# A change to a kernel

A Trainium2 kernel in raw Bass. Each change is traced through the code before it is run; then its result is given, and at the end why.

## The inputs

From the reference program:

~~~python
kernel_name = 'mk_vit_tower_cls_d1_tok_img768_r4_34ed23'
~~~

The reference program's inputs, by name, type and shape:

~~~text
x: float32 [16, 128, 128, 3]
cls_tok: float32 [1, 1, 192]
L0_tok_W: float32 [768, 192]
L0_tok_b: float32 [192]
L0_attn_Wq: float32 [12, 192, 16]
L0_attn_Wk: float32 [12, 192, 16]
L0_attn_Wv: float32 [12, 192, 16]
L0_attn_bq: float32 [12, 16]
L0_attn_bk: float32 [12, 16]
L0_attn_bv: float32 [12, 16]
L0_attn_Wo: float32 [192, 192]
L0_attn_bo: float32 [192]
L0_ffn_slot_params: float32 [192, 8, 4]
L0_ffn_scale: float32 []
L0_ffn_W_down: float32 [8, 192, 24]
L0_ffn_b_down: float32 [8, 24]
L0_ffn_W_up: float32 [8, 24, 192]
L0_ffn_b_up: float32 [8, 192]
~~~

## The kernel

This version passes the check below. Parts that the changes do not touch are left out, as marked.

~~~python
from contextlib import ExitStack
import concourse.bass as bass
from concourse import mybir
F32 = mybir.dt.float32
BF16 = mybir.dt.bfloat16
ALU = mybir.AluOpType
ACT = mybir.ActivationFunctionType
AX = mybir.AxisListType
B, NPATCH, D, PIX = 16, 64, 192, 768
HEADS, HD = 12, 16
TOK = NPATCH + 1
EXPERTS, SLOTS, HID = 8, 4, 24
NS = EXPERTS * SLOTS
PAIRS = B // 2
KC = 2
DC = D // KC
PC = PIX // 128
HC = HEADS // KC
HP = HEADS // 2
HPC = HP // KC
VW = 2 * HD + 2
QW = 32
NG = EXPERTS // 4
GROUPS = B // 4
EARLY_IMAGES = B - 4
ACT_HEADS = 3
SM_SCALE = HD ** -0.5
LN_EPS = 1e-5
L2_EPS = 1e-6
MASKED = -1e30
FIELDS_A = [("cls", D), ("btok", D), ("bo", D), ("bv", D), ("bq", KC), ("bk", KC), ("scale", 1)]
FIELDS_B = [("wq", KC * D), ("wk", KC * D), ("wv", KC * D)]
FIELDS_C = [("wo", KC * D), ("slots", KC * NS), ("wdown", KC * EXPERTS * QW), ("wup", NG * D), ("bdown", NG), ("bup", D)]
def width(fields):
    return sum(n for _, n in fields)
def offsets(fields):
    at, out = 0, {}
    for name, n in fields:
        out[name] = (at, n)
        at += n
    return out
def vit_tower_kernel(nc, xt, wtok, pack_a, pack_b, pack_c, out_tok, out_cls):
    with ExitStack() as ctx:
        def sb(name, shape, dt=F32):
            return ctx.enter_context(nc.sbuf_tensor(name, shape, dt))
        def sem(name):
            return ctx.enter_context(nc.semaphore(name))
        ident = sb("ident", [128, 128])
# ... lines 49 to 54 left out
        powers = sb("powers", [128, 3])
        halves = sb("halves", [DC, KC, SLOTS])
        wt = sb("wt", [128, PC, D])
        pa = sb("pa", [128, width(FIELDS_A)])
        pb = sb("pb", [DC, width(FIELDS_B)])
        pc = sb("pc", [128, width(FIELDS_C)])
        def field(name):
            for tile, fields in ((pa, FIELDS_A), (pb, FIELDS_B), (pc, FIELDS_C)):
                if name in offsets(fields):
                    a, n = offsets(fields)[name]
                    return tile[:, a:a + n]
        cls_in, b_tok, b_o, b_v = field("cls"), field("btok"), field("bo"), field("bv")
        b_q, b_k, slot_scale = field("bq"), field("bk"), field("scale")
        w_q = field("wq").rearrange("p (k n) -> p k n", k=KC)
        w_k = field("wk").rearrange("p (k n) -> p k n", k=KC)
# ... lines 70 to 104 left out
        xn_last = sb("xn_last", [128, D])
# ... lines 106 to 139 left out
        cc_sum = sb("cc_sum", [64, 1])
        cc_inv = sb("cc_inv", [64, 1])
        cc = sb("cc", [64, 4, NS])
        cls_comb_t = sb("cls_comb_t", [128, GROUPS, B])
        cls_out = sb("cls_out", [B, D])
        idle = sb("idle", [128, 2 * 128], BF16)
        table = sb("table", [128, 1])
        bank = [ctx.enter_context(nc.psum_tensor(f"bank{i}", [128, 512], F32)) for i in (4, 5, 6, 7)]
        s_ps = ctx.enter_context(nc.psum_tensor("s_ps", [128, KC, 512], F32))
        pt_ps = ctx.enter_context(nc.psum_tensor("pt_ps", [128, 2, 512], F32))
        qx_ps, kl_ps, vm_ps, o_ps = bank
        cls_ps = pt_ps[:, 0, :]
        cls_end_ps = s_ps[:, 1, :]
        tok_first_ps, tok_second_ps = vm_ps, s_ps[:, 0, :]
        hid_ps = s_ps[:, 0, :]
        ys_bank = [s_ps[:, 1, :], pt_ps[:, 0, :], pt_ps[:, 1, :], vm_ps]
        y_bank = [o_ps, pt_ps[:, 0, :], pt_ps[:, 1, :]]
        yc_ps = s_ps[:, 1, :]
        last_context_ps = pt_ps[:, 0, :]
        in_next, in_a, in_b, in_c = (sem(n) for n in ("in_next", "in_a", "in_b", "in_c"))
        in_first, in_wt = [sem("in_first_0"), sem("in_first_1")], [sem("in_wt_0"), sem("in_wt_1")]
        const_a, hidden_zero, slot_step, cls_step = (sem(n) for n in ("const_a", "hidden_zero", "slot_step", "cls_step"))
        idle_ready, cls_values, cls_bo, cls_xn_col, slot_inv_ready = (sem(n) for n in (
            "idle_ready", "cls_values", "cls_bo", "cls_xn_col", "slot_inv_ready"))
        (tok_done, ln1t_done, qk_done, v_done, s_done, pta_done, ptb_done, pv_done, ot_done, wo_done, xnt_done,
         ll_done, dc_done, xx_done) = (sem(n) for n in (
             "tok_done", "ln1t_done", "qk_done", "v_done", "s_done", "pta_done", "ptb_done", "pv_done", "ot_done",
             "wo_done", "xnt_done", "ll_done", "dc_done", "xx_done"))
        (h_ready, hbo_ready, ln1_step, ln1t_ready, q_ready, k_ready, km_act_ready, km_dve_ready, v_ready, smax_ready, ssub_ready,
         probs_ready, pta_ready, ptb_ready, pinv_ready, ctx_ready, ctxt_ready, h1_ready, ln2_step, xnt_ready,
         cmax_ready, cexp_ready, cinv_ready, comb_ready, dmax_ready, dexp_ready, dinv_ready, disp_ready,
         dcls_ready, dispt_ready, combt_ready, slots_ready) = (sem(n) for n in (
# ... lines 172 to 175 left out
             "comb_ready", "dmax_ready", "dexp_ready", "dinv_ready", "disp_ready", "dcls_ready", "dispt_ready",
             "combt_ready", "slots_ready"))
        passed = sem("passed")
        hid_done, hid_ready, ys_done, ys_ready, y_done, y_ready, yc_done, yc_ready, out_sp, out_act = (sem(n) for n in (
            "hid_done", "hid_ready", "ys_done", "ys_ready", "y_done", "y_ready", "yc_done", "yc_ready",
            "out_sp", "out_act"))
        SLOT_STEPS = 10
        WAIT_INPUTS, WAIT_EMBEDDING, WAIT_NORM1, WAIT_KEYS, WAIT_NORM2, WAIT_SOFTMAX, WAIT_GELU, WAIT_BIAS = (
            12, 0, 8, 0, 13, 0, 12, 6)
        IDENT, POWERS, HEAD_MASK, CAUSAL, CLS_HEADS, SLOT_MASK, CONSTANTS = 2, 5, 8, 12, 15, 18, 23
        LN1_STEPS, LN2_STEPS = 5, 7
        names = ("stats mean var_eps rstd ln ln_turned ln_t v_ps v v_heads v_turned v_t wo_ps h".split()
                 + [f"norm2_{i}" for i in range(1, LN2_STEPS)]
                 + "xn xn_turned xn_t logits max exp inv comb comb_turned comb_t".split())
        CLS = {name: i + 1 for i, name in enumerate(names)}
        def has(eng, s, n):
            if not isinstance(n, int) or n > 0:
                eng.wait_ge(s, n)
        def settled(eng):
            eng.sem_inc(passed, 1)
        def capped(n):
            return min(n, PAIRS) if isinstance(n, int) else n
        def all_slots(eng, run):
            def peeled(first, end):
                for t in range(first, end):
                    run(t, lambda k: 0 <= t + k < PAIRS)
            peeled(1, 2)
            with eng.Fori(2, PAIRS - 2) as t:
                run(t, lambda k: True)
            peeled(PAIRS - 2, PAIRS - 1)
        PC_PARTS = [slice(0, PC // 2), slice(PC // 2, PC)]
        block = ctx.enter_context(nc.Block())
        @block.sync
        def _(sp):
            for i, part in enumerate(PC_PARTS):
                sp.dma_start(wt[:, part, :], wtok[:, part, :]).then_inc(in_wt[i], 16)
            sp.dma_start(xt_next[:, :, :], xt[1]).then_inc(in_next, 16)
            sp.dma_start(pb[:, :], pack_b).then_inc(in_b, 16)
            sp.dma_start(pc[:, :], pack_c).then_inc(in_c, 16)
            with sp.Fori(2, PAIRS) as p:
                sp.wait_ge(tok_done, p)
                sp.dma_start(xt_next[:, :, :], xt[p]).then_inc(in_next, 16)
            for first, end in ((0, 3), (3, PAIRS - 2), (PAIRS - 1, PAIRS)):
                sp.wait_ge(y_ready, end)
                sp.dma_start(out_tok[:, first:end, :], h_all[:, first:end, :]).then_inc(out_sp, 16)
            sp.wait_ge(yc_ready, 1)
            sp.dma_start(out_cls, cls_out[:, :]).then_inc(out_sp, 16)
            sp.wait_ge(out_sp, 16 * 4)
        @block.gpsimd
        def _(pool):
            made = [0]
            def then(instruction):
                made[0] += 1
                instruction.then_inc(const_a, 1)
                pool.wait_ge(const_a, made[0])
            def keep(tile, compare, fill, base, pattern, channel):
                then(pool.affine_select(out=tile, in_=tile, compare_op=compare, fill=fill, base=base,
                                        pattern=pattern, channel_multiplier=channel))
# ... lines 234 to 257 left out
            def power(dst, src, exponents, step, n):
                pool.wait_ge(step, n)
                pool.tensor_tensor(dst, src, exponents, ALU.pow).then_inc(step, 1)
            def norm1_power(p):
                power(ln1_rstd[:, 1:2], ln1_rstd[:, 0:1], powers[:, 0:1], ln1_step, LN1_STEPS * p + 3)
            def residual(p):
                pool.wait_ge(h_ready, p + 1)
                pool.tensor_tensor(h_all[:, p, :], h_tok[:, :], b_o, ALU.add).then_inc(hbo_ready, 1)
            def norm2_powers(p):
                power(ln2_s[:, 2:4], ln2_s[:, 0:2], powers[:, 1:3], ln2_step, LN2_STEPS * p + 3)
            def cls_share(p):
                pool.wait_ge(disp_ready, p + 1)
                has(pool, xx_done, p)
                settled(pool)
                pool.tensor_scalar(disp_cls[:, :], ident[0:64, 0:64], disp[:, 128:129], None,
                                   ALU.mult).then_inc(dcls_ready, 1)
            def slot(t, there):
                norm2_powers(t - 1)
                if there(2):
                    norm1_power(t + 2)
                    residual(t + 2)
                cls_share(t - 1)
            pool.wait_ge(in_a, 16)
            norm1_power(0)
            power(c_rstd[:, 1:2], c_rstd[:, 0:1], powers[0:64, 0:1], cls_step, CLS["var_eps"])
            residual(0)
            norm1_power(1)
            residual(1)
            late_masks()
            power(slot_ss[:, :, :], slot_ss[:, :, :], halves[:, :, :], slot_step, 6)
            power(c2_s[:, 2:4], c2_s[:, 0:2], powers[0:64, 1:3], cls_step, CLS["norm2_3"])
            norm1_power(2)
# ... lines 290 to 296 left out
        def _(pe):
            mm, tr = pe.matmul, pe.transpose
            def two_transposes(dst, src, rows):
                for kc in range(KC):
                    last = tr(dst[0:DC, kc * rows:(kc + 1) * rows], src[0:rows, kc * DC:(kc + 1) * DC],
                              ident[0:rows, 0:rows])
                return last
            def two_chunks(dst, lhs, rhs, first=True):
                for kc in range(KC):
                    last = mm(dst, lhs(kc), rhs(kc), start=first and kc == 0, stop=kc == KC - 1)
                return last
            def keep_clock(n, bank):
                for _ in range(n):
                    mm(bank[:, 0:2 * 128], idle[:, 0:128], idle[:, :], start=True, stop=True)
            def cls_part(result):
                if result == "ln_turned":
                    pe.wait_ge(cls_step, CLS["ln"])
                    two_transposes(cls_ps, cls_ln, 64).then_inc(cls_step, 1)
                if result == "v_ps":
                    pe.wait_ge(cls_step, CLS["ln_t"])
                    two_chunks(cls_ps[0:64, 0:D], lambda k: cls_ln_t[:, k, :], lambda k: w_v[:, k, :])\
                        .then_inc(cls_step, 1)
                if result == "v_turned":
                    pe.wait_ge(cls_step, CLS["v_heads"])
                    two_transposes(cls_ps, cls_v, 64).then_inc(cls_step, 1)
                if result == "wo_ps":
                    pe.wait_ge(in_c, 16)
                    pe.wait_ge(cls_step, CLS["v_t"])
                    two_chunks(cls_ps[0:64, 0:D], lambda k: cls_v_t[:, k, :], lambda k: w_o[:, k, :])\
                        .then_inc(cls_step, 1)
                if result == "xn_turned":
                    pe.wait_ge(cls_step, CLS["xn"])
                    pe.wait_ge(q_ready, 2)
                    two_transposes(qx_ps, cls_xn, 64).then_inc(cls_step, 1)
                if result == "logits":
                    two_chunks(cls_end_ps[0:64, 0:NS], lambda k: cls_xn_t[:, k, :], lambda k: slot_dirs[:, k, 0, :])\
                        .then_inc(cls_step, 1)
                if result == "comb_turned":
                    pe.wait_ge(cls_step, CLS["comb"])
                    tr(cls_end_ps[:, 0:64], cc[:, :, :].rearrange("p b s -> p (b s)"), ident[0:64, 0:64])\
                        .then_inc(cls_step, 1)
            def queries_and_keys(p):
                pe.wait_ge(ln1t_ready, p + 1)
                has(pe, combt_ready, p - 2)
                has(pe, dispt_ready, p - 2)
                has(pe, ctxt_ready, p - 1)
                for m in range(KC):
                    q_rhs = lambda k: ln1_t[:, k, :, 1:TOK]
                    k_rhs = lambda k: ln1_t[:, k, :, :]
                    two_chunks(qx_ps[0:DC, m * 128:(m + 1) * 128], lambda k: w_q[:, k, m * DC:(m + 1) * DC], q_rhs)
                    last = two_chunks(kl_ps[0:DC, m * 2 * TOK:(m + 1) * 2 * TOK],
                                      lambda k: w_k[:, k, m * DC:(m + 1) * DC], k_rhs)
                last.then_inc(qk_done, 1)
            def embedding(p, bank, first=False):
                if not first:
                    pe.wait_ge(in_next, 16 * p)
                has(pe, slots_ready, p - 3)
                has(pe, v_ready, p - 1)
                x = xt_first if first else xt_next
                for c in range(PC):
                    for i, part in enumerate(PC_PARTS):
                        if first and c == part.start:
                            pe.wait_ge(in_wt[i], 16)
                            pe.wait_ge(in_first[i], 16)
                    last = mm(bank[:, 0:D], x[:, c, :], wt[:, c, :], start=c == 0, stop=c == PC - 1)
                last.then_inc(tok_done, 1)
            def values(p):
                has(pe, h_ready, capped(p + 2))
                two_chunks(vm_ps[0:64, 0:D], lambda k: ln1_t[:, k, 0, 1:TOK], lambda k: w_v[:, k, :])
                two_chunks(vm_ps[64:128, 0:D], lambda k: ln1_t[:, k, 1, 1:TOK], lambda k: w_v[:, k, :])\
                    .then_inc(v_done, 1)
            def scores(p, m, early):
                if m == 0:
                    if early and p == 0:
                        pe.wait_ge(const_a, CAUSAL)
                    pe.wait_ge(q_ready, p + 1)
                    pe.wait_ge(km_act_ready, p + 1)
                    pe.wait_ge(km_dve_ready, p + 1)
                has(pe, ssub_ready, KC * (p - 1) + m + 1)
                dst = s_ps[:, m, 0:HC * TOK]
                mm(dst, ident_b[:, :], causal[:, :, :].rearrange("p h j -> p (h j)"), start=True, stop=False,
                   skip_group_check=True)
                for b in range(2):
                    last = mm(s_ps[64 * b:64 * b + 64, m, 0:HC * TOK], q_t[:, m, 64 * b:64 * b + 64],
                              k_heads[:, m, b, :, :].rearrange("d h j -> d (h j)"), start=False, stop=True,
                              skip_group_check=True)
                last.then_inc(s_done, 1)
# ... lines 384 to 409 left out
            def turn_context(p, bank):
                pe.wait_ge(ctx_ready, p + 1)
                if bank is not last_context_ps:
                    has(pe, cexp_ready, p)
                    has(pe, dexp_ready, p)
                two_transposes(bank, ctx_n, 128).then_inc(ot_done, 1)
            def turn_norm1(p):
                pe.wait_ge(ln1_step, LN1_STEPS * (p + 1))
                has(pe, ctx_ready, p - 1)
                two_transposes(o_ps, ln1, 128).then_inc(ln1t_done, 1)
            def projection(p):
                pe.wait_ge(ctxt_ready, p + 1)
                has(pe, ln1t_ready, capped(p + 3))
                two_chunks(o_ps[:, 0:D], lambda k: ctx_t[:, k, :], lambda k: w_o[:, k, :]).then_inc(wo_done, 1)
            def turn_norm2(p, tokens):
                pe.wait_ge(ln2_step, LN2_STEPS * (p + 1))
                has(pe, q_ready, capped(p + 3))
                two_transposes(qx_ps, tokens, 128).then_inc(xnt_done, 1)
            def logits(p, early):
                pe.wait_ge(xnt_ready, p + 1)
                has(pe, k_ready, capped(p + 3))
                if early and p == 0:
                    pe.wait_ge(cls_xn_col, 1)
                    pe.wait_ge(const_a, SLOT_MASK)
                    pe.wait_ge(slot_step, SLOT_STEPS)
                two_chunks(kl_ps[:, 0:NS], lambda k: xn_t[:, k, 0:128], lambda k: slot_dirs[:, k, 0, :])
                mm(kl_ps[0:64, 64:64 + 129], ident_b[0:64, 0:64], slot_mask[:, :], start=True, stop=False)
                two_chunks(kl_ps[0:64, 64:64 + 129],
                           lambda k: slot_dirs[:, k, :, :].rearrange("p b s -> p (b s)"),
                           lambda k: xn_t[:, k, :], first=False).then_inc(ll_done, 1)
            def turn_weights(p):
                pe.wait_ge(disp_ready, p + 1)
                pe.wait_ge(comb_ready, p + 1)
                settled(pe)
                tr(qx_ps[:, 128:256], comb[:, :, :, :].rearrange("p c b s -> p (c b s)"), ident[:, :])
                tr(qx_ps[:, 0:64], disp[:, 0:128], ident[0:64, 0:64]).then_inc(dc_done, 1)
            def slot_inputs(p, tokens):
                pe.wait_ge(dispt_ready, p + 1)
                pe.wait_ge(dcls_ready, p + 1)
                has(pe, v_ready, capped(p + 3))
                for kc in range(KC):
                    mm(vm_ps[0:DC, kc * 64:(kc + 1) * 64], tokens[:, kc * DC:(kc + 1) * DC], disp_t[:, :],
                       start=True, stop=False)
                    last = mm(vm_ps[0:DC, kc * 64:(kc + 1) * 64], cls_xn[:, kc * DC:(kc + 1) * DC],
                              disp_cls[:, :], start=False, stop=True)
                last.then_inc(xx_done, 1)
# ... lines 456 to 480 left out
            def hidden_units(images):
                for n in range(EXPERTS):
                    g, j = divmod(n, 4)
                    at = g * 64 + images.start * SLOTS
                    last = two_chunks(hid_ps[32 * j:32 * j + 32, at:at + len(images) * SLOTS],
                                      lambda k: w_down[:, k, n, :],
                                      lambda k: slots_t[:, k, images.start:images.stop, n * SLOTS:(n + 1) * SLOTS])
                last.then_inc(hid_done, 1)
            def slot_outputs(c):
                for g in range(NG):
                    if c == GROUPS - 1:
                        pe.wait_ge(hid_ready, EXPERTS + 4 * (g + 1))
                    last = mm(ys_bank[c][:, 0:D],
                              hidden[:, g, 4 * c:4 * c + 4, :, :].rearrange("p b e s -> p (b e s)"),
                              w_up[:, g, :], start=g == 0, stop=g == NG - 1)
                last.then_inc(ys_done, 1)
            def token_outputs(p):
                pe.wait_ge(combt_ready, p + 1)
                if p == 0:
                    pe.wait_ge(h1_ready, PAIRS)
                pe.wait_ge(ys_ready, max(p // 2 + 1, min(p + 1, len(y_bank))))
                has(pe, y_ready, p + 1 - len(y_bank))
                half = slice(64 * (p % 2), 64 * (p % 2) + 64)
                mm(y_bank[p % 3][:, 0:D], comb_t[half, p, :], y_slots[half, p // 2, :], start=True, stop=True)\
                    .then_inc(y_done, 1)
            def cls_outputs(c):
                pe.wait_ge(ys_ready, c + 1)
                last = mm(yc_ps[0:B, 0:D], cls_comb_t[:, c, :], y_slots[:, c, :], start=c == 0, stop=c == GROUPS - 1)
                if c == GROUPS - 1:
                    last.then_inc(yc_done, 1)
            pe.wait_ge(idle_ready, 1)
            keep_clock(WAIT_INPUTS, vm_ps)
            embedding(0, tok_first_ps, True)
            embedding(1, tok_second_ps)
            pe.wait_ge(const_a, IDENT)
            turn_norm1(0)
            cls_part("ln_turned")
            keep_clock(WAIT_NORM1, qx_ps)
            pe.wait_ge(cls_step, CLS["ln_t"])
            pe.wait_ge(in_b, 16)
            queries_and_keys(0)
            cls_part("v_ps")
            values(0)
            turn_norm1(1)
            cls_part("v_turned")
            pe.wait_ge(q_ready, 1)
            pe.wait_ge(k_ready, 1)
            queries_and_keys(1)
            scores(0, 0, True)
            scores(0, 1, True)
            cls_part("wo_ps")
            embedding(2, vm_ps)
            pe.wait_ge(cls_bo, 1)
            turn_probs(0)
            context(0, True)
# ... lines 536 to 549 left out
            keep_clock(WAIT_SOFTMAX, vm_ps)
            context(PAIRS - 1, True)
            turn_norm2(PAIRS - 2, xn)
            turn_context(PAIRS - 1, last_context_ps)
            logits(PAIRS - 2, True)
            projection(PAIRS - 1)
            turn_weights(PAIRS - 2)
            cls_part("comb_turned")
            pe.wait_ge(cls_step, CLS["comb_t"])
            pe.wait_ge(hid_ready, EXPERTS)
            slot_outputs(0)
            slot_outputs(1)
            slot_inputs(PAIRS - 2, xn)
            pe.wait_ge(combt_ready, PAIRS - 1)
            turn_norm2(PAIRS - 1, xn_last)
            slot_outputs(2)
            logits(PAIRS - 1, True)
            for p in range(3):
                token_outputs(p)
            cls_outputs(0)
            turn_weights(PAIRS - 1)
            for p in range(3, EARLY_IMAGES // 2):
                token_outputs(p)
# ... lines 573 to 584 left out
        def _(dve):
# ... lines 586 to 593 left out
            def cls_statistics():
                dve.bn_stats(c_bn[:, :], cls_in[0:64]).then_inc(cls_step, 1)
                dve.wait_ge(cls_step, CLS["stats"])
                dve.bn_aggr(c_mv[:, :], c_bn[:, :]).then_inc(cls_step, 1)
                dve.wait_ge(cls_step, CLS["mean"])
                dve.tensor_scalar(c_rstd[:, 0:1], c_mv[:, 1:2], LN_EPS, None, ALU.add).then_inc(cls_step, 1)
            def cls_norm():
                dve.wait_ge(cls_step, CLS["rstd"])
                dve.tensor_scalar(cls_ln[:, :], cls_in[0:64], c_mv[:, 0:1], c_rstd[:, 1:2], ALU.subtract, ALU.mult)\
                   .then_inc(cls_step, 1)
            def cls_value():
                dve.wait_ge(cls_step, CLS["v_ps"])
                dve.tensor_tensor(cls_v[:, :], cls_ps[0:64, 0:D], b_v[0:64], ALU.add).then_inc(cls_step, 1)
                dve.wait_ge(cls_step, CLS["v"])
                dve.tensor_copy(cls_v_heads[:, :, 0:2 * HD], cls_v[0:HEADS].rearrange("h (p w) -> h p w", p=HP))\
                   .then_inc(cls_step, 1)
                dve.wait_ge(cls_step, CLS["v_heads"])
                dve.wait_ge(const_a, CLS_HEADS)
                dve.tensor_tensor(cls_v_heads[:, :, 0:2 * HD], cls_v_heads[:, :, 0:2 * HD],
                                  cls_head_mask[:, :, 0:2 * HD], ALU.mult)
                dve.tensor_copy(cls_v_heads[:, :, 2 * HD:VW], cls_head_mask[:, :, 2 * HD:VW])\
                   .then_inc(cls_values, 1)
# ... lines 616 to 624 left out
            def norm2_scaled(mv, s, src, dst, step, base):
                dve.wait_ge(step, base + 4)
                dve.tensor_scalar(s[:, 4:5], s[:, 2:3], L2_EPS, s[:, 3:4], ALU.mult, ALU.add).then_inc(step, 1)
                dve.wait_ge(step, base + 5)
                dve.reciprocal(s[:, 5:6], s[:, 4:5]).then_inc(step, 1)
                dve.wait_ge(step, base + 6)
                dve.tensor_scalar(dst, src, mv[:, 0:1], s[:, 5:6], ALU.subtract, ALU.mult).then_inc(step, 1)
            def cls_output():
                dve.wait_ge(cls_step, CLS["wo_ps"])
                dve.tensor_tensor(cls_h[:, :], cls_ps[0:64, 0:D], b_o[0:64], ALU.add).then_inc(cls_bo, 1)
                dve.wait_ge(cls_bo, 1)
                dve.tensor_tensor(cls_h[:, :], cls_h[:, :], cls_in[0:64], ALU.add).then_inc(cls_step, 1)
                dve.wait_ge(cls_step, CLS["h"])
                norm2_variance(c2_bn, c2_mv, c2_s, cls_h[:, :], cls_step, CLS["h"])
            def cls_norm2():
                norm2_scaled(c2_mv, c2_s, cls_h[:, :], cls_xn[:, :], cls_step, CLS["h"])
            def cls_largest_logit():
                dve.wait_ge(cls_step, CLS["logits"])
                dve.tensor_reduce(cc_max[:, :], cls_end_ps[0:64, 0:NS], AX.X, ALU.max, negate=True)\
                   .then_inc(cls_step, 1)
            def cls_weights():
                dve.wait_ge(cls_step, CLS["exp"])
                dve.reciprocal(cc_inv[:, :], cc_sum[:, :]).then_inc(cls_step, 1)
                dve.wait_ge(cls_step, CLS["inv"])
                for b in range(4):
                    last = dve.tensor_scalar(cc[:, b, :], cc_exp[:, :], cc_inv[:, 0:1], None, ALU.mult)
                last.then_inc(cls_step, 1)
            def cls_rows():
                dve.wait_ge(cls_step, CLS["comb_turned"])
                dve.wait_ge(const_a, CONSTANTS)
                dve.tensor_scalar(cls_comb_t[:, :, :], cls_row_mask[:, :, :], cls_end_ps[:, 0:1], None, ALU.mult)\
                   .then_inc(cls_step, 1)
            def slot_directions():
                dve.wait_ge(in_c, 16)
                dve.tensor_tensor(slot_sq[:, :, :], slots_in, slots_in, ALU.mult).then_inc(slot_step, 1)
                dve.wait_ge(slot_step, 5)
                dve.tensor_reduce(slot_ss[:, :, :], slot_sq[:, :, :].rearrange("d k (n s) -> d k s n", s=SLOTS),
                                  AX.X, ALU.add).then_inc(slot_step, 1)
                dve.wait_ge(slot_step, 7)
                dve.tensor_scalar(slot_ss[:, :, :], slot_ss[:, :, :], L2_EPS, None, ALU.add).then_inc(slot_step, 1)
                dve.wait_ge(slot_step, 8)
                dve.reciprocal(slot_inv[:, :, :], slot_ss[:, :, :]).then_inc(slot_step, 1)
                dve.wait_ge(slot_step, 9)
                dve.tensor_scalar(slot_inv[:, :, :], slot_inv[:, :, :], slot_scale[0:DC], None, ALU.mult)\
                   .then_inc(slot_inv_ready, 1)
                dve.wait_ge(slot_inv_ready, 1)
                for k in range(KC):
                    for b in range(2):
                        last = dve.tensor_tensor(
                            slot_dirs[:, k, b, :].rearrange("d (n s) -> d n s", s=SLOTS),
                            slots_in[:, k, :].rearrange("d (n s) -> d n s", s=SLOTS),
                            slot_inv[:, k, :].unsqueeze(1).to_broadcast([DC, EXPERTS, SLOTS]), ALU.mult)
                last.then_inc(slot_step, 1)
            def largest_scores(p):
                src = s_ps[:, :, 0:HC * TOK].rearrange("p m (h j) -> p m h j", j=TOK)
                for m in range(KC):
                    dve.wait_ge(s_done, KC * p + m + 1)
                    dve.tensor_reduce(s_max[:, m * HC:(m + 1) * HC], src[:, m], AX.X, ALU.max).then_inc(smax_ready, 1)
                for m in range(KC):
                    dve.wait_ge(smax_ready, KC * p + m + 1)
                    has(dve, probs_ready, KC * (p - 1) + m + 1)
                    dve.tensor_tensor(
                        s_sub[:, m * HC:(m + 1) * HC, :], src[:, m],
                        s_max[:, m * HC:(m + 1) * HC].unsqueeze(2).to_broadcast([128, HC, TOK]), ALU.subtract)\
                       .then_inc(ssub_ready, 1)
            def residual_and_variance(p):
                dve.wait_ge(wo_done, p + 1)
                dve.wait_ge(hbo_ready, p + 1)
                dve.tensor_tensor(h_all[:, p, :], o_ps[:, 0:D], h_all[:, p, :], ALU.add).then_inc(h1_ready, 1)
                dve.wait_ge(h1_ready, p + 1)
                norm2_variance(ln2_bn, ln2_mv, ln2_s, h_all[:, p, :], ln2_step, LN2_STEPS * p)
            def norm2(p, tokens):
                if tokens is xn:
                    has(dve, xx_done, p)
                norm2_scaled(ln2_mv, ln2_s, h_all[:, p, :], tokens[:, :], ln2_step, LN2_STEPS * p)
            def spread_keys(p, early):
                dve.wait_ge(k_ready, p + 1)
                has(dve, s_done, KC * p)
                if early and p == 0:
                    dve.wait_ge(const_a, HEAD_MASK)
                for h in range(ACT_HEADS, HC):
                    last = dve.tensor_scalar(k_heads[:, :, :, h, :],
                                             k_t[:, :, :].rearrange("d m (b j) -> d m b j", j=TOK),
                                             head_mask[:, h:h + 1], None, ALU.mult)
                last.then_inc(km_dve_ready, 1)
            def norm1_statistics(p, bank):
                dve.wait_ge(tok_done, p + 1)
                has(dve, hbo_ready, p)
                has(dve, ln1_step, LN1_STEPS * p)
                dve.tensor_tensor(h_tok[:, :], bank[:, 0:D], b_tok, ALU.add).then_inc(h_ready, 1)
                dve.wait_ge(h_ready, p + 1)
                dve.bn_stats(ln1_bn[:, :], h_tok[:, :]).then_inc(ln1_step, 1)
                dve.wait_ge(ln1_step, LN1_STEPS * p + 1)
                settled(dve)
                dve.bn_aggr(ln1_mv[:, :], ln1_bn[:, :]).then_inc(ln1_step, 1)
                dve.wait_ge(ln1_step, LN1_STEPS * p + 2)
                dve.tensor_scalar(ln1_rstd[:, 0:1], ln1_mv[:, 1:2], LN_EPS, None, ALU.add).then_inc(ln1_step, 1)
            def norm1(p):
                dve.wait_ge(ln1_step, LN1_STEPS * p + 4)
                has(dve, ln1t_done, p)
                dve.tensor_scalar(ln1[:, :], h_tok[:, :], ln1_mv[:, 0:1], ln1_rstd[:, 1:2],
                                  ALU.subtract, ALU.mult).then_inc(ln1_step, 1)
            def largest_logits(p):
                dve.wait_ge(ll_done, p + 1)
                has(dve, cexp_ready, p)
                has(dve, dexp_ready, p)
                dve.tensor_reduce(c_max[:, :], kl_ps[:, 0:NS], AX.X, ALU.max, negate=True).then_inc(cmax_ready, 1)
                dve.tensor_reduce(d_max[:, :], kl_ps[0:64, 64:64 + 129], AX.X, ALU.max, negate=True)\
                   .then_inc(dmax_ready, 1)
# ... lines 734 to 745 left out
            def routing_weights(p):
                dve.wait_ge(cexp_ready, p + 1)
                dve.reciprocal(c_inv[:, :], c_sum[:, :]).then_inc(cinv_ready, 1)
                dve.wait_ge(dexp_ready, p + 1)
                dve.reciprocal(d_inv[:, :], d_sum[:, :]).then_inc(dinv_ready, 1)
                dve.wait_ge(cinv_ready, p + 1)
                has(dve, dc_done, p)
                has(dve, dcls_ready, p)
                for b in range(2):
                    rows = slice(64 * b, 64 * b + 64)
                    last = dve.tensor_scalar(comb[rows, :, b, :], c_exp[rows].unsqueeze(1).to_broadcast([64, 2, NS]),
                                             c_inv[rows, 0:1], None, ALU.mult)
                last.then_inc(comb_ready, 1)
                dve.wait_ge(dinv_ready, p + 1)
                dve.tensor_scalar(disp[:, :], d_exp[:, :], d_inv[:, 0:1], None, ALU.mult).then_inc(disp_ready, 1)
            def spread_values(p):
                dve.wait_ge(v_done, p + 1)
                has(dve, pv_done, p)
                for b in range(2):
                    rows = slice(64 * b, 64 * b + 64)
                    for e in range(2):
                        head = lambda x: x[rows].rearrange("p (i e d) -> p e i d", e=2, d=HD)[:, e]
                        last = dve.tensor_tensor(v_pairs[64 * e:64 * e + 64, b, :, HD * e:HD * e + HD],
                                                 head(vm_ps[:, 0:D]), head(b_v), ALU.add)
                last.then_inc(v_ready, 1)
# ... lines 771 to 784 left out
            def slot_biases(c):
                dve.wait_ge(ys_done, c + 1)
                dve.tensor_tensor(y_slots[:, c, :], ys_bank[c][:, 0:D], b_up, ALU.add).then_inc(ys_ready, 1)
            def token_residual(p):
                dve.wait_ge(y_done, p + 1)
                dve.tensor_tensor(h_all[:, p, :], y_bank[p % 3][:, 0:D], h_all[:, p, :], ALU.add).then_inc(y_ready, 1)
            dve.wait_ge(in_a, 16)
            norm1_statistics(0, tok_first_ps)
            cls_statistics()
            norm1(0)
            cls_norm()
            norm1_statistics(1, tok_second_ps)
            cls_value()
            norm1(1)
            spread_keys(0, True)
            spread_values(0)
            slot_directions()
            largest_scores(0)
            cls_output()
            spread_keys(1, True)
            norm1_statistics(2, vm_ps)
            cls_norm2()
            norm1(2)
            normalise_context(0)
            spread_values(1)
            all_slots(dve, slot)
# ... lines 811 to 813 left out
            cls_largest_logit()
            normalise_context(PAIRS - 1)
            largest_logits(PAIRS - 2)
            cls_weights()
            residual_and_variance(PAIRS - 1)
            routing_weights(PAIRS - 2)
            norm2(PAIRS - 1, xn_last)
            cls_rows()
            slot_biases(0)
            slot_biases(1)
            largest_logits(PAIRS - 1)
            slot_biases(2)
            routing_weights(PAIRS - 1)
            for p in range(EARLY_IMAGES // 2):
# ... lines 828 to 832 left out
            dve.tensor_tensor(cls_out[:, :], yc_ps[0:B, 0:D], cls_h[0:B, :], ALU.add).then_inc(yc_ready, 1)
        @block.scalar
        def _(act):
            for i, part in enumerate(PC_PARTS):
                act.dma_start(xt_first[:, part, :], xt[0, :, part, :]).then_inc(in_first[i], 16)
            act.dma_start(pa[:, :], pack_a).then_inc(in_a, 16)
            def load_table(function):
                act.wait_ge(idle_ready, 1)
                act.activation(table[:, :], table[:, :], function)
            def halves_of(ps, n):
                return ps[0:DC, 0:2 * n].rearrange("p (k r) -> p k r", k=KC)
            def exponentials(p):
                has(act, ptb_done, p)
                for m in range(KC):
                    heads = slice(m * HC, (m + 1) * HC)
                    act.wait_ge(ssub_ready, KC * p + m + 1)
                    last = act.activation(probs[:, heads, :], s_sub[:, heads, 1:TOK], ACT.Exp, scale=SM_SCALE)
                    if m == KC - 1:
                        last = act.activation(probs_cls[:, :], s_sub[:, :, 0], ACT.Exp, scale=SM_SCALE)
                    last.then_inc(probs_ready, 1)
            def queries(p):
                act.wait_ge(qk_done, p + 1)
                has(act, s_done, KC * p)
                for m in range(KC):
                    last = act.activation(q_t[:, m, :], qx_ps[0:DC, m * 128:(m + 1) * 128], ACT.Identity,
                                          bias=b_q[0:DC, m:m + 1])
                last.then_inc(q_ready, 1)
            def keys(p):
                has(act, km_dve_ready, p)
                for m in range(KC):
                    last = act.activation(k_t[:, m, :], kl_ps[0:DC, m * 2 * TOK:(m + 1) * 2 * TOK], ACT.Identity,
                                          bias=b_k[0:DC, m:m + 1])
                last.then_inc(k_ready, 1)
            def spread_keys(p, early):
                if early and p == 0:
                    act.wait_ge(const_a, HEAD_MASK)
                act.wait_ge(k_ready, p + 1)
                for h in range(ACT_HEADS):
                    last = act.activation(k_heads[:, :, :, h, :],
                                          k_t[:, :, :].rearrange("d m (b j) -> d m b j", j=TOK), ACT.Copy,
                                          scale=head_mask[:, h:h + 1])
                last.then_inc(km_act_ready, 1)
            def turned_norm2(p):
                act.wait_ge(xnt_done, p + 1)
                has(act, ll_done, p)
                act.activation(xn_t[:, :, 0:128], halves_of(qx_ps, 128), ACT.Copy).then_inc(xnt_ready, 1)
            def turned_probs(p):
                act.wait_ge(pta_done, p + 1)
# ... lines 881 to 886 left out
            def routing(p):
                act.wait_ge(cmax_ready, p + 1)
                act.wait_ge(dmax_ready, p + 1)
                has(act, comb_ready, p)
                act.activation(c_exp[:, :], kl_ps[:, 0:NS], ACT.Exp, bias=c_max[:, 0:1],
                               accum_out=c_sum[:, 0:1]).then_inc(cexp_ready, 1)
                has(act, disp_ready, p)
                act.activation(d_exp[:, :], kl_ps[0:64, 64:64 + 129], ACT.Exp, bias=d_max[:, 0:1],
                               accum_out=d_sum[:, 0:1]).then_inc(dexp_ready, 1)
            def turned_weights(p):
                act.wait_ge(dc_done, p + 1)
                has(act, xx_done, p)
                act.activation(disp_t[:, :], qx_ps[:, 0:64], ACT.Copy).then_inc(dispt_ready, 1)
                act.activation(comb_t[:, p, :], qx_ps[:, 128:256], ACT.Copy).then_inc(combt_ready, 1)
            def turned_context(p, bank):
                act.wait_ge(ot_done, p + 1)
                has(act, wo_done, p)
                act.activation(ctx_t[:, :, :], halves_of(bank, 128), ACT.Copy).then_inc(ctxt_ready, 1)
# ... lines 905 to 912 left out
            def slot_inputs(p):
                act.wait_ge(xx_done, p + 1)
                act.activation(slots_t[:, :, bass.ds(2 * p, 2), :].rearrange("d k b s -> d k (b s)"),
                               halves_of(vm_ps, 64), ACT.Copy).then_inc(slots_ready, 1)
            def slot(t, there):
                exponentials(t)
# ... lines 919 to 929 left out
            def hidden_units(images):
                for n in range(EXPERTS):
                    g, j = divmod(n, 4)
                    rows = slice(32 * j, 32 * j + 32)
                    at = g * 64 + images.start * SLOTS
                    act.activation(hidden[rows, g, images.start:images.stop, n, :],
                                   hid_ps[rows, at:at + len(images) * SLOTS].rearrange("p (b s) -> p b s", s=SLOTS),
                                   ACT.Gelu, bias=b_down[rows, g:g + 1]).then_inc(hid_ready, 1)
            turned_norm1(0)
            act.wait_ge(cls_step, CLS["ln_turned"])
# ... lines 940 to 944 left out
            spread_keys(0, True)
            act.wait_ge(cls_step, CLS["v_turned"])
            act.activation(cls_v_t[:, :, :], halves_of(cls_ps, 64), ACT.Copy).then_inc(cls_step, 1)
            queries(1)
# ... lines 949 to 952 left out
            act.wait_ge(cls_step, CLS["xn_turned"])
            act.activation(cls_xn_t[:, :, :], halves_of(qx_ps, 64), ACT.Copy).then_inc(cls_step, 1)
            act.activation(xn_t[:, :, 128:129], halves_of(qx_ps, 64)[:, :, 0:1], ACT.Copy).then_inc(cls_xn_col, 1)
            turned_context(0, kl_ps)
            turned_norm1(2)
# ... lines 958 to 964 left out
            turned_context(PAIRS - 1, last_context_ps)
            routing(PAIRS - 2)
            act.wait_ge(hid_done, 1)
            act.wait_ge(hidden_zero, 1)
            hidden_units(range(0, EARLY_IMAGES))
            turned_weights(PAIRS - 2)
            load_table(ACT.Exp)
            slot_inputs(PAIRS - 2)
            turned_norm2(PAIRS - 1)
            routing(PAIRS - 1)
            load_table(ACT.Gelu)
            turned_weights(PAIRS - 1)
            slot_inputs(PAIRS - 1)
            act.wait_ge(hid_done, 2)
            hidden_units(range(EARLY_IMAGES, B))
            act.wait_ge(y_ready, PAIRS - 1)
            act.dma_start(out_tok[:, PAIRS - 2, :], h_all[:, PAIRS - 2, :]).then_inc(out_act, 16)
            act.wait_ge(out_act, 16)
def _packed(np, fields, arrays, rows):
    got = np.zeros((rows, width(fields)), np.float32)
    at = 0
    for name, n in fields:
        a = arrays[name]
        got[:a.shape[0], at:at + n] = a.reshape(a.shape[0], n)
        at += n
    return got
def kernel(**inputs):
# ... lines 992 to 998 left out
    wt = a["tok_W"].reshape(PC, 128, D).transpose(1, 0, 2)
    def rows(v, n=128):
        return np.broadcast_to(v.reshape(1, -1), (n, v.size))
    def chunks(w):
        return w.reshape(KC, DC, -1).transpose(1, 0, 2)
    def heads(w):
        return chunks(w.transpose(1, 0, 2).reshape(D, D))
    wdown = np.zeros((DC, KC, EXPERTS, QW), np.float32)
    wdown[:, :, :, :HID] = chunks(a["ffn_W_down"].transpose(1, 0, 2)).reshape(DC, KC, EXPERTS, HID)
    wup = np.zeros((4, QW, NG, D), np.float32)
    wup[:, :HID] = a["ffn_W_up"].reshape(NG, 4, HID, D).transpose(1, 2, 0, 3)
    bdown = np.zeros((4, QW, NG), np.float32)
    bdown[:, :HID] = a["ffn_b_down"].reshape(NG, 4, HID).transpose(1, 2, 0)
    bup = np.broadcast_to(a["ffn_b_up"][None, :, None, :], (4, EXPERTS, SLOTS, D)).reshape(128, D)
    pack_a = _packed(np, FIELDS_A, {
        "cls": rows(a["cls_tok"]), "btok": rows(a["tok_b"]), "bo": rows(a["attn_bo"]), "bv": rows(a["attn_bv"]),
        "bq": a["attn_bq"].reshape(KC, DC).T, "bk": a["attn_bk"].reshape(KC, DC).T,
        "scale": rows(a["ffn_scale"])}, 128)
    pack_b = _packed(np, FIELDS_B, {
        "wq": heads(a["attn_Wq"]), "wk": heads(a["attn_Wk"]), "wv": heads(a["attn_Wv"])}, DC)
    pack_c = _packed(np, FIELDS_C, {
        "wo": chunks(a["attn_Wo"]), "slots": chunks(a["ffn_slot_params"].reshape(D, NS)), "wdown": wdown,
        "wup": wup.reshape(128, NG * D), "bdown": bdown.reshape(128, NG), "bup": bup}, 128)
    nc = bacc.Bacc("TRN2", target_bir_lowering=False, num_devices=1)
    arrays, args = {}, []
    for name, v in (("xt", x), ("wtok", wt), ("pack_a", pack_a), ("pack_b", pack_b), ("pack_c", pack_c)):
        arrays[name] = np.ascontiguousarray(v)
        args.append(nc.dram_tensor(name, arrays[name].shape, F32, kind="ExternalInput").ap())
    args.append(nc.dram_tensor("out_tok", (128, PAIRS, D), F32, kind="ExternalOutput").ap())
    args.append(nc.dram_tensor("out_cls", (B, D), F32, kind="ExternalOutput").ap())
    vit_tower_kernel(nc, *args)
    r = run_bass_kernel_spmd(nc, [arrays], core_ids=[0])
    out = np.empty((B, TOK, D), np.float32)
# ... lines 1032 to 1035 left out
~~~

## The check

Each version is built for the chip and then run in the instruction-level simulator with its race detector on. The run must end, and the outputs must be finite and agree with the reference within bounds. A version can fail by a data race, a semaphore race, a deadlock, NaN or inf, wrong values, a read of memory that it has not written, or a refusal by the build. The simulator fills memory that was never written with NaN and refuses most reads of bytes that still belong to an earlier tile. The race detector takes semaphore waits and drains, with what follows from them, as order. Queue order serves between TensorE's matmuls and transposes, except in the row-tile case below; on another engine it does not order a compute instruction's write after an earlier compute instruction's read, whatever the distance. It also counts as data races, when nothing orders them, two engines on one PSUM bank and 32-partition quadrant, reads included; two matmuls from different row tiles of one tiling mode into one bank and quadrant; and two Pool instructions in which different Q7 cores both read or both write the same 16 partitions, the cores being counted from each operand's start partition. A wait on an engine's compute instruction covers its earlier compute instructions. Most reads of SBUF or PSUM bytes last written under another tensor's name are refused, padding included.

## Change 1, to the kernel above

~~~diff
--- before.py
+++ after.py
@@ -28,8 +28,9 @@
 LN_EPS = 1e-5
 L2_EPS = 1e-6
 MASKED = -1e30
-FIELDS_A = [("cls", D), ("btok", D), ("bo", D), ("bv", D), ("bq", KC), ("bk", KC), ("scale", 1)]
+FIELDS_A = [("cls", D), ("btok", D), ("bq", KC), ("bk", KC), ("scale", 1)]
 FIELDS_B = [("wq", KC * D), ("wk", KC * D), ("wv", KC * D)]
+FIELDS_D = [("bo", D), ("bv", D)]
 FIELDS_C = [("wo", KC * D), ("slots", KC * NS), ("wdown", KC * EXPERTS * QW), ("wup", NG * D), ("bdown", NG), ("bup", D)]
 def width(fields):
     return sum(n for _, n in fields)
@@ -39,7 +40,7 @@
         out[name] = (at, n)
         at += n
     return out
-def vit_tower_kernel(nc, xt, wtok, pack_a, pack_b, pack_c, out_tok, out_cls):
+def vit_tower_kernel(nc, xt, wtok, pack_a, pack_b, pack_d, pack_c, out_tok, out_cls):
     with ExitStack() as ctx:
         def sb(name, shape, dt=F32):
             return ctx.enter_context(nc.sbuf_tensor(name, shape, dt))
@@ -58,8 +59,9 @@
         pa = sb("pa", [128, width(FIELDS_A)])
         pb = sb("pb", [DC, width(FIELDS_B)])
         pc = sb("pc", [128, width(FIELDS_C)])
+        pd = sb("pd", [128, width(FIELDS_D)])
         def field(name):
-            for tile, fields in ((pa, FIELDS_A), (pb, FIELDS_B), (pc, FIELDS_C)):
+            for tile, fields in ((pa, FIELDS_A), (pb, FIELDS_B), (pc, FIELDS_C), (pd, FIELDS_D)):
                 if name in offsets(fields):
                     a, n = offsets(fields)[name]
                     return tile[:, a:a + n]
@@ -143,7 +145,7 @@
         cls_comb_t = sb("cls_comb_t", [128, GROUPS, B])
         cls_out = sb("cls_out", [B, D])
         idle = sb("idle", [128, 2 * 128], BF16)
-        table = sb("table", [128, 1])
+        table = sb("table", [128, 3])
         bank = [ctx.enter_context(nc.psum_tensor(f"bank{i}", [128, 512], F32)) for i in (4, 5, 6, 7)]
         s_ps = ctx.enter_context(nc.psum_tensor("s_ps", [128, KC, 512], F32))
         pt_ps = ctx.enter_context(nc.psum_tensor("pt_ps", [128, 2, 512], F32))
@@ -156,7 +158,7 @@
         y_bank = [o_ps, pt_ps[:, 0, :], pt_ps[:, 1, :]]
         yc_ps = s_ps[:, 1, :]
         last_context_ps = pt_ps[:, 0, :]
-        in_next, in_a, in_b, in_c = (sem(n) for n in ("in_next", "in_a", "in_b", "in_c"))
+        in_next, in_a, in_b, in_c, in_d = (sem(n) for n in ("in_next", "in_a", "in_b", "in_c", "in_d"))
         in_first, in_wt = [sem("in_first_0"), sem("in_first_1")], [sem("in_wt_0"), sem("in_wt_1")]
         const_a, hidden_zero, slot_step, cls_step = (sem(n) for n in ("const_a", "hidden_zero", "slot_step", "cls_step"))
         idle_ready, cls_values, cls_bo, cls_xn_col, slot_inv_ready = (sem(n) for n in (
@@ -180,8 +182,8 @@
             "hid_done", "hid_ready", "ys_done", "ys_ready", "y_done", "y_ready", "yc_done", "yc_ready",
             "out_sp", "out_act"))
         SLOT_STEPS = 10
-        WAIT_INPUTS, WAIT_EMBEDDING, WAIT_NORM1, WAIT_KEYS, WAIT_NORM2, WAIT_SOFTMAX, WAIT_GELU, WAIT_BIAS = (
-            12, 0, 8, 0, 13, 0, 12, 6)
+        WAIT_INPUTS, WAIT_NORM1, WAIT_COPY, WAIT_NORM2, WAIT_SOFTMAX, WAIT_ROUTING, WAIT_GELU, WAIT_BIAS = (
+            15, 8, 6, 13, 8, 20, 12, 6)
         IDENT, POWERS, HEAD_MASK, CAUSAL, CLS_HEADS, SLOT_MASK, CONSTANTS = 2, 5, 8, 12, 15, 18, 23
         LN1_STEPS, LN2_STEPS = 5, 7
         names = ("stats mean var_eps rstd ln ln_turned ln_t v_ps v v_heads v_turned v_t wo_ps h".split()
@@ -277,9 +279,9 @@
                     norm1_power(t + 2)
                     residual(t + 2)
                 cls_share(t - 1)
-            pool.wait_ge(in_a, 16)
             norm1_power(0)
             power(c_rstd[:, 1:2], c_rstd[:, 0:1], powers[0:64, 0:1], cls_step, CLS["var_eps"])
+            pool.wait_ge(in_d, 16)
             residual(0)
             norm1_power(1)
             residual(1)
@@ -512,20 +514,21 @@
             keep_clock(WAIT_INPUTS, vm_ps)
             embedding(0, tok_first_ps, True)
             embedding(1, tok_second_ps)
+            keep_clock(WAIT_NORM1, qx_ps)
             pe.wait_ge(const_a, IDENT)
             turn_norm1(0)
             cls_part("ln_turned")
-            keep_clock(WAIT_NORM1, qx_ps)
+            keep_clock(WAIT_COPY, qx_ps)
             pe.wait_ge(cls_step, CLS["ln_t"])
             pe.wait_ge(in_b, 16)
             queries_and_keys(0)
+            turn_norm1(1)
+            values(0)
             cls_part("v_ps")
-            values(0)
-            turn_norm1(1)
-            cls_part("v_turned")
             pe.wait_ge(q_ready, 1)
             pe.wait_ge(k_ready, 1)
             queries_and_keys(1)
+            cls_part("v_turned")
             scores(0, 0, True)
             scores(0, 1, True)
             cls_part("wo_ps")
@@ -553,17 +556,18 @@
             turn_context(PAIRS - 1, last_context_ps)
             logits(PAIRS - 2, True)
             projection(PAIRS - 1)
+            cls_part("comb_turned")
+            keep_clock(WAIT_ROUTING, vm_ps)
             turn_weights(PAIRS - 2)
-            cls_part("comb_turned")
             pe.wait_ge(cls_step, CLS["comb_t"])
             pe.wait_ge(hid_ready, EXPERTS)
             slot_outputs(0)
+            pe.wait_ge(combt_ready, PAIRS - 1)
+            turn_norm2(PAIRS - 1, xn_last)
             slot_outputs(1)
             slot_inputs(PAIRS - 2, xn)
-            pe.wait_ge(combt_ready, PAIRS - 1)
-            turn_norm2(PAIRS - 1, xn_last)
+            logits(PAIRS - 1, True)
             slot_outputs(2)
-            logits(PAIRS - 1, True)
             for p in range(3):
                 token_outputs(p)
             cls_outputs(0)
@@ -602,6 +606,7 @@
                 dve.tensor_scalar(cls_ln[:, :], cls_in[0:64], c_mv[:, 0:1], c_rstd[:, 1:2], ALU.subtract, ALU.mult)\
                    .then_inc(cls_step, 1)
             def cls_value():
+                dve.wait_ge(in_d, 16)
                 dve.wait_ge(cls_step, CLS["v_ps"])
                 dve.tensor_tensor(cls_v[:, :], cls_ps[0:64, 0:D], b_v[0:64], ALU.add).then_inc(cls_step, 1)
                 dve.wait_ge(cls_step, CLS["v"])
@@ -654,12 +659,13 @@
                 dve.wait_ge(const_a, CONSTANTS)
                 dve.tensor_scalar(cls_comb_t[:, :, :], cls_row_mask[:, :, :], cls_end_ps[:, 0:1], None, ALU.mult)\
                    .then_inc(cls_step, 1)
-            def slot_directions():
+            def slot_squares():
                 dve.wait_ge(in_c, 16)
                 dve.tensor_tensor(slot_sq[:, :, :], slots_in, slots_in, ALU.mult).then_inc(slot_step, 1)
                 dve.wait_ge(slot_step, 5)
                 dve.tensor_reduce(slot_ss[:, :, :], slot_sq[:, :, :].rearrange("d k (n s) -> d k s n", s=SLOTS),
                                   AX.X, ALU.add).then_inc(slot_step, 1)
+            def slot_directions():
                 dve.wait_ge(slot_step, 7)
                 dve.tensor_scalar(slot_ss[:, :, :], slot_ss[:, :, :], L2_EPS, None, ALU.add).then_inc(slot_step, 1)
                 dve.wait_ge(slot_step, 8)
@@ -794,13 +800,14 @@
             norm1(0)
             cls_norm()
             norm1_statistics(1, tok_second_ps)
+            norm1(1)
             cls_value()
-            norm1(1)
             spread_keys(0, True)
             spread_values(0)
-            slot_directions()
+            slot_squares()
             largest_scores(0)
             cls_output()
+            slot_directions()
             spread_keys(1, True)
             norm1_statistics(2, vm_ps)
             cls_norm2()
@@ -817,8 +824,8 @@
             cls_weights()
             residual_and_variance(PAIRS - 1)
             routing_weights(PAIRS - 2)
+            cls_rows()
             norm2(PAIRS - 1, xn_last)
-            cls_rows()
             slot_biases(0)
             slot_biases(1)
             largest_logits(PAIRS - 1)
@@ -836,9 +843,10 @@
             for i, part in enumerate(PC_PARTS):
                 act.dma_start(xt_first[:, part, :], xt[0, :, part, :]).then_inc(in_first[i], 16)
             act.dma_start(pa[:, :], pack_a).then_inc(in_a, 16)
-            def load_table(function):
+            act.dma_start(pd[:, :], pack_d).then_inc(in_d, 16)
+            def load_table(function, into):
                 act.wait_ge(idle_ready, 1)
-                act.activation(table[:, :], table[:, :], function)
+                act.activation(table[:, into:into + 1], table[:, 0:1], function)
             def halves_of(ps, n):
                 return ps[0:DC, 0:2 * n].rearrange("p (k r) -> p k r", k=KC)
             def exponentials(p):
@@ -968,11 +976,11 @@
             act.wait_ge(hidden_zero, 1)
             hidden_units(range(0, EARLY_IMAGES))
             turned_weights(PAIRS - 2)
-            load_table(ACT.Exp)
+            turned_norm2(PAIRS - 1)
+            load_table(ACT.Exp, 1)
             slot_inputs(PAIRS - 2)
-            turned_norm2(PAIRS - 1)
             routing(PAIRS - 1)
-            load_table(ACT.Gelu)
+            load_table(ACT.Gelu, 2)
             turned_weights(PAIRS - 1)
             slot_inputs(PAIRS - 1)
             act.wait_ge(hid_done, 2)
@@ -1011,9 +1019,10 @@
     bdown[:, :HID] = a["ffn_b_down"].reshape(NG, 4, HID).transpose(1, 2, 0)
     bup = np.broadcast_to(a["ffn_b_up"][None, :, None, :], (4, EXPERTS, SLOTS, D)).reshape(128, D)
     pack_a = _packed(np, FIELDS_A, {
-        "cls": rows(a["cls_tok"]), "btok": rows(a["tok_b"]), "bo": rows(a["attn_bo"]), "bv": rows(a["attn_bv"]),
+        "cls": rows(a["cls_tok"]), "btok": rows(a["tok_b"]),
         "bq": a["attn_bq"].reshape(KC, DC).T, "bk": a["attn_bk"].reshape(KC, DC).T,
         "scale": rows(a["ffn_scale"])}, 128)
+    pack_d = _packed(np, FIELDS_D, {"bo": rows(a["attn_bo"]), "bv": rows(a["attn_bv"])}, 128)
     pack_b = _packed(np, FIELDS_B, {
         "wq": heads(a["attn_Wq"]), "wk": heads(a["attn_Wk"]), "wv": heads(a["attn_Wv"])}, DC)
     pack_c = _packed(np, FIELDS_C, {
@@ -1021,7 +1030,7 @@
         "wup": wup.reshape(128, NG * D), "bdown": bdown.reshape(128, NG), "bup": bup}, 128)
     nc = bacc.Bacc("TRN2", target_bir_lowering=False, num_devices=1)
     arrays, args = {}, []
-    for name, v in (("xt", x), ("wtok", wt), ("pack_a", pack_a), ("pack_b", pack_b), ("pack_c", pack_c)):
+    for name, v in (("xt", x), ("wtok", wt), ("pack_a", pack_a), ("pack_b", pack_b), ("pack_d", pack_d), ("pack_c", pack_c)):
         arrays[name] = np.ascontiguousarray(v)
         args.append(nc.dram_tensor(name, arrays[name].shape, F32, kind="ExternalInput").ap())
     args.append(nc.dram_tensor("out_tok", (128, PAIRS, D), F32, kind="ExternalOutput").ap())
~~~

### Trace

1. Hunks in order.
- `FIELDS_A` loses `bo` and `bv`; new `FIELDS_D`, argument `pack_d`, tile `pd`, semaphore `in_d`.
- `table` grows to 3 columns.
- `WAIT_*`: `WAIT_EMBEDDING` and `WAIT_KEYS` go, `WAIT_COPY` 6 and `WAIT_ROUTING` 20 arrive, `WAIT_INPUTS` 12 to 15, `WAIT_SOFTMAX` 0 to 8.
- Pool: the `in_a` wait goes; an `in_d` wait stands before `residual(0)`.
- PE prologue: `keep_clock` on `qx_ps` moves; `turn_norm1(1)` goes before `values(0)`, `v_ps` after it, `v_turned` after `queries_and_keys(1)`.
- PE tail: `comb_turned` and 20 matmuls into `vm_ps` precede `turn_weights(6)`; `turn_norm2(7)` precedes `slot_outputs(1)`, and `logits(7)` precedes `slot_outputs(2)`.
- DVE: `in_d` wait in `cls_value`; slot work split; `norm1(1)` and `cls_rows` earlier.
- ACT: DMA of `pd`; `load_table` writes column `into`; `turned_norm2(7)` earlier.
- Host: packs `pack_d` and passes it before `pack_c`.

2. Do the arguments and packed fields match? The signature reads `pack_a, pack_b, pack_d, pack_c`, and the host list has the same order. `pd` is 384 columns on 128 rows, as `_packed` makes it. `pa` shrinks by the same 384, so SBUF grows only by `table`. `field` searches all four tiles.

3. Who reads `b_o` and `b_v` before `pd` lands? Pool's first reader is `residual(0)`, directly after `pool.wait_ge(in_d, 16)`. DVE's readers are `cls_value`, which waits `in_d` first, then `spread_values(0)` and `cls_output`, both later. A DMA has landed at the full 16, as the Trainium skill's DMA page states; `in_d` has one producer.

4. Does Pool still need `in_a`? `norm1_power(0)` waits `ln1_step` 3. DVE posts that after `dve.wait_ge(in_a, 16)`. The cls power waits `cls_step` 3, and Pool's exponents come from its own constants. No printed Pool operand lies in `pa` any more.

5. `cls_step` values: ln 5, ln_turned 6, ln_t 7, v_ps 8, v 9, v_heads 10, v_turned 11, v_t 12, wo_ps 13, h 14, comb 28, comb_turned 29, comb_t 30. Each producer still waits for its predecessor: `v_ps` is issued after PE's wait for 7, `v_turned` waits 10, `wo_ps` waits 12. No value can be met by another increment.

6. Prologue cycle? DVE runs `norm1_statistics(1)`, needing `hbo_ready` 1 from Pool after `in_d`. `norm1(1)` needs `ln1_step` 9 from Pool's `norm1_power(1)` and `ln1t_done` 1 from PE. PE then passes `turn_norm1(1)` at 10, `values(0)` at `h_ready` 2, and issues `v_ps`, which releases `cls_value`. `queries_and_keys(1)` needs `ln1t_ready` 2. In the passing order, `queries(1)` on ACT needs `qk_done` 2, so `turned_norm1(1)` must already precede `queries(1)`, and nothing printed between the `v_turned` wait and `queries(1)` is that call. It stands in the unseen lines before `spread_keys(0, True)`. ACT therefore does not wait for `v_turned` first, and there is no cycle.

7. Banks in that stretch. `turn_norm1(1)` writes `o_ps`, whose earlier reader is `turned_norm1(0)`; `queries_and_keys(0)` waited for `ln1t_ready` 1. `values(0)` writes `vm_ps` after `h_ready` 2, past the embedding read. `v_ps` and `v_turned` write `cls_ps` after 7 and 10, so the ACT and DVE reads are over. Both `qx_ps` clock runs precede any reader of `qx_ps`.

8. Can ACT overwrite `ln1_t` while `values(0)` reads it? Before, `ln1t_done` 2 came after `values(0)` in PE order and covered it. Now `turn_norm1(1)` posts first, so protection would have to be inside `turned_norm1`, such as a `v_done` wait. Its body is left out, as are the loop's PE order and its need for such a wait. This stays open; no printed line shows an unordered write.

9. Slot split. `slot_squares` posts 5 and 6, Pool's power waits 6 and posts 7, and `slot_directions` waits 7, 8, 9 and reaches 10. Between them stand `largest_scores(0)` and `cls_output`. These need scores and `wo_ps`; the PE lines leading there wait for no `slot_step`. The Pool power for `slot_ss` precedes the `norm2_3` power, and its value 6 comes before `cls_output`. `norm2_variance` is partly unseen but unchanged.

10. `keep_clock(WAIT_SOFTMAX, vm_ps)` used to emit nothing; now 8 matmuls write `vm_ps`. Are its readers finished? `slot_inputs(5)` waits `v_ready` capped to 8, closing DVE's `spread_values(7)`. ACT's read of `slot_inputs(5)` posts `slots_ready` 6. Early `hidden_units` read `slots_t` of pairs 0 to 5, and no printed call for them follows the clock run, though `hid_ready` is waited on soon after; they are issued earlier, in left-out lines. The passing version had to order that SBUF read after ACT's write, which places PE past ACT's `vm_ps` read. `WAIT_ROUTING` then writes `vm_ps` with no printed new reader since.

11. Tail, PE. `comb_turned` waits 28, so the max and exp reads of `cls_end_ps` are over. `slot_outputs(0)` overwrites that bank after `comb_t` 30. `turn_norm2(7)` writes `qx_ps` after `combt_ready` 7, whose ACT instruction follows the `disp_t` copy. `slot_outputs(1)` takes `pt_ps[:, 0, :]`, freed by `ctxt_ready` 8 in `projection(7)`. `logits(7)` writes `kl_ps` after `turn_weights(6)` waited for comb and disp 7, past both exponentials.

12. Tail, waits. DVE: `residual_and_variance(7)`, `routing_weights(6)`, `cls_rows` at 29, `norm2(7)`. PE issues `comb_turned` after `projection(7)` and needs no DVE work later than `cls_weights`. ACT: `turned_weights(6)`, `turned_norm2(7)` on `xnt_done` 8, `slot_inputs(6)` on `xx_done` 7. PE issues these in the same order. DVE's `slot_biases(0)`, `(1)`, `largest_logits(7)`, `slot_biases(2)` matches PE exactly. `xn_t` is rewritten only after `ll_done` 7.

13. Later reuse. `turn_weights(7)` writes `qx_ps` after `xnt_ready` 8, which `logits(7)` already waited for. `token_outputs(0)` takes `o_ps` after `h1_ready` 8. Pairs 1 and 2 wait `ys_ready` 2 and 3, and `cls_outputs(0)` reuses `s_ps[:, 1, :]` after those. These PE waits remove the bank conflicts.

14. `load_table` reads column 0 and writes 1 or 2, so no write meets an earlier read. The initial fill of `table` and any unseen one-argument call or use of `WAIT_KEYS` are left out; both printed calls carry two arguments.

15. Weighing: every printed chain closes. The riskiest new access is the `vm_ps` clock run, closed by `has(pe, v_ready, capped(p + 3))` together with the `slots_ready` order that early hidden units require. The main doubt is step 8, a possible data race on `ln1_t` decided by unseen lines. The forecast is a pass.

Verdict before the run: it passes the check (chance of passing: 66 in 100).

### Result

The version passed the check.

## Why change 1 passed

A near version failed with a data race:

~~~text
RaceCondition: Single-core race (core 0)
READ(table) without proper synchronization with prior op WRITE(table) which is Activation instruction #189, but this READ is only synchronized with Activation instructions through #188.
Prior Instruction I-1721 : ACT Activation wait:S[idle_ready]>=1 out=[dt.float32@table_set:[[1, 128], [1, 1]]] in=[dt.float32@table_set:[[1, 128], [1, 1]], 0, 1, 0] func=ActivationFunctionType.Exp 
Current Instruction I-1731 : ACT Activation wait:S[idle_ready]>=1 out=[dt.float32@table_set:[[1, 128], [1, 1]]] in=[dt.float32@table_set:[[1, 128], [1, 1]], 0, 1, 0] func=ActivationFunctionType.Gelu 
~~~

From that version to this one:

~~~diff
--- before.py
+++ after.py
@@ -146,5 +146,5 @@
         cls_out = sb("cls_out", [B, D])
         idle = sb("idle", [128, 2 * 128], BF16)
-        table = sb("table", [128, 1])
+        table = sb("table", [128, 3])
         bank = [ctx.enter_context(nc.psum_tensor(f"bank{i}", [128, 512], F32)) for i in (4, 5, 6, 7)]
         s_ps = ctx.enter_context(nc.psum_tensor("s_ps", [128, KC, 512], F32))
@@ -845,7 +845,7 @@
             act.dma_start(pa[:, :], pack_a).then_inc(in_a, 16)
             act.dma_start(pd[:, :], pack_d).then_inc(in_d, 16)
-            def load_table(function):
+            def load_table(function, into):
                 act.wait_ge(idle_ready, 1)
-                act.activation(table[:, :], table[:, :], function)
+                act.activation(table[:, into:into + 1], table[:, 0:1], function)
             def halves_of(ps, n):
                 return ps[0:DC, 0:2 * n].rearrange("p (k r) -> p k r", k=KC)
@@ -978,8 +978,8 @@
             turned_weights(PAIRS - 2)
             turned_norm2(PAIRS - 1)
-            load_table(ACT.Exp)
+            load_table(ACT.Exp, 1)
             slot_inputs(PAIRS - 2)
             routing(PAIRS - 1)
-            load_table(ACT.Gelu)
+            load_table(ACT.Gelu, 2)
             turned_weights(PAIRS - 1)
             slot_inputs(PAIRS - 1)
~~~

The easiest place to break was the scratch column that `load_table` touches, since the same edit moves `turned_norm2(PAIRS - 1)` ahead of the Exp load. In the near version both loads ran `act.activation(table[:, :], table[:, :], function)`. The message names the pair: the Gelu load reads `table` after the Exp load, Activation #189, wrote it, with order only through #188.

The printed call order makes #188 `turned_norm2(PAIRS - 1)`, the instruction before that load. Its `xnt_ready` goes to PE `logits(7)`, then `ll_done`, DVE `largest_logits(7)` and `cmax_ready`, on which `routing(7)` waits. That covers Activation work up to #188 and not the load behind it. `slot_inputs(6)` posts `slots_ready`, but nothing printed brings that back to ACT before the Gelu load.

In the kernel before the change the Exp load stood ahead of `turned_norm2(7)`, so the same chain covered it.

Here `act.activation(table[:, into:into + 1], table[:, 0:1], function)` writes columns 1 and 2 and reads column 0, which neither load writes. The rule comes from the check and message: off TensorE, a read needs a semaphore chain or an explicit drain covering the earlier write, even on one engine. The Trainium skill measures a similar stale read on ScalarE, for an accumulator output used as the next `scale`.

On a chip. No chip run of this version is shown, and a pass in the simulator leaves that open.

The trace in hindsight. The forecast was right. Step 14 looked at the deciding line and gave the true fact, "column 0 and writes 1 or 2", but it closed only a write against an earlier read. The near version's fault was the opposite case, a read after the earlier load's write, and the chain through `xnt_ready` that the move broke was not traced. Step 15 ranked the `vm_ps` clock run as riskiest. Steps 6, 8, 10 and 14 rested on left-out lines. The pass settles, for the simulator, the `ln1_t` doubt of step 8, the `vm_ps` order of step 10, and the unseen fill and calls of step 14.

To carry over. When a ScalarE instruction that posts a semaphore is moved ahead of an unsignalled one that writes a scratch tile, check whether a later read of that tile on the same engine still has a wait chain covering the write, or reads bytes that no such instruction writes.
